# A change to a kernel

A Trainium2 kernel in raw Bass. Each change is traced through the code before it is run; then its result is given, and at the end why.

## The inputs

The reference program's inputs, by name, type and shape:

~~~text
x: float32 [100000, 16]
src: int32 [50000]
dst: int32 [50000]
edge_attr_16: float32 [50000, 16]
L0_gnn_W_msg: float32 [16, 256]
L0_gnn_b_msg: float32 [256]
L0_gnn_W_attn: float32 [16, 256]
L0_gnn_b_attn: float32 [256]
L1_gnn_W1_l: float32 [16, 32]
L1_gnn_b1: float32 [32]
L1_gnn_W1_r: float32 [16, 32]
L1_gnn_W2_l: float32 [32, 16]
L1_gnn_b2: float32 [16]
L1_gnn_W2_r: float32 [32, 16]
~~~

## The kernel

This version passes the check below. Parts that the changes do not touch are left out, as marked.

~~~python
from contextlib import ExitStack
import concourse.bass as bass
from concourse import mybir
import numpy as np
f32 = mybir.dt.float32
bf16 = mybir.dt.bfloat16
i32 = mybir.dt.int32
ALU = mybir.AluOpType
ACT = mybir.ActivationFunctionType
AX = mybir.AxisListType
P = 128
N, E, F = 100000, 50000, 16
HID = 32
CH = F * F
CHUNK = 512
J = CHUNK // P
Q = 2
T = Q * J
ITE = Q * CHUNK
NI = -(-E // ITE)
EP = NI * ITE
NC = EP // CHUNK
EK = F + 1
X_PARTS = (0, 0, 0, 1, 1, 2)
W_PARTS = (0, 1, 2, 0, 1, 0)
NP = len(X_PARTS)
XK = NP * EK
HS = 3 * F
LK = 2 * F
G = P // LK
RW = 3 * F
NK = 32
NT = -(-N // (P * NK))
# ... lines 34 to 39 stand in the diff
EPS = 1.0e-5
class It:
    def __init__(self, use, slot, depth=2):
        self.use, self.slot, self.depth = use, slot, depth
        self.i = depth * use + slot
# ... lines 45 to 60 stand in the diff
def spread(ap, n):
    return ap.unsqueeze(2).broadcast_to([ap.shape[0], ap.shape[1], n])
def gnn_program(nc, x, src, dst, efeat, w_msg, b_msg, w_attn, b_attn, w1l, b1, w1r, w2l, b2, w2r, out):
    meta = nc.dram_tensor("meta", (NC * P, MW), i32).ap()
    keep_d = nc.dram_tensor("keep_d", (1, EP), f32).ap()
    mask_d = nc.dram_tensor("mask_d", (1, EP), f32).ap()
    rc_d = nc.dram_tensor("rc_d", (NI, P, T), f32).ap()
    wide = nc.dram_tensor("wide", ((N + EP) * XW, 1), f32).ap()
    xs_d = nc.dram_tensor("xs_d", (NI, P, T * XW), f32).ap()
    h_d = nc.dram_tensor("h_d", (EP, F), f32).ap()
    f_tab = nc.dram_tensor("f_tab", (EP + P, F), f32).ap()
    a_tab = nc.dram_tensor("a_tab", (EP + P, F), f32).ap()
    node_tab = nc.dram_tensor("node_tab", (N + EP, RW), f32).ap()
# ... lines 74 to 76 left out
    with ExitStack() as ctx:
# ... lines 78 to 81 left out
        gate, pool_gate = sem("gate"), sem("pool_gate")
# ... lines 83 to 97 left out
        edge_softmax(nc, sem, gate, pool_gate, x, efeat, meta_v, xs_d, wide, f_v, mask_d, node_tab,
                     identb, in_sel, out_sum, wam)
        first_hop(nc, sem, gate, pool_gate, xs_d, h_v, a_v, rc_d, f_tab, keep_d, ident)
        second_hop(nc, sem, gate, pool_gate, xs_d, meta_v, h_v, f_v, a_v, rc_d, a_tab, keep_d, node_tab, ident, w1, b1c, w2g)
        node_pass(nc, sem, gate, pool_gate, x, node_tab, out, ident, ones3, w1, b1c, w2n, b2r)
def setup(nc, m_loaded, x, src, dst, meta, keep_d, mask_d, f_tab, a_tab,
# ... lines 104 to 107 left out
    with ExitStack() as ctx:
# ... lines 109 to 126 left out
        metan = sb("metan", [NC, P, 4, J], i32)
# ... lines 128 to 133 left out
        def layer_weights(groups):
            for g in groups:
                lo = g * LK
                yield w1[lo:lo + F, lo:lo + HID], w1r
                yield w1[lo + F:lo + LK, lo:lo + HID], w1l
                yield b1c[lo:lo + HID, :], b1.rearrange("(k o) -> k o", o=1)
                yield w2g[lo:lo + HID, g, :], w2l
                yield w2n[lo:lo + HID, g * F:(g + 1) * F], w2r
        ctx.enter_context(nc.allow_non_contiguous_dma(reason="one edge before and after each chunk"))
        with nc.Block() as block:
            @block.sync
            def _(sp):
# ... lines 146 to 161 left out
            def _(act):
# ... lines 163 to 183 left out
            def _(pool):
# ... lines 185 to 194 left out
            def _(dve):
# ... lines 196 to 212 left out
                nc.vector.tensor_tensor(off[:, :], off[:, :], is_end[:, :], ALU.mult).then_inc(v_prod, 1)
# ... lines 214 to 218 left out
                nc.vector.tensor_scalar(metan[:, :, 3, :], fold(off[:, :]), float(XW), float(N * XW + F), ALU.mult, ALU.add).then_inc(v_out, 1)
# ... lines 220 to 222 left out
                nc.vector.tensor_scalar(mask[:, :], is_end[:, :], -BIG, None, ALU.mult).then_inc(v_out, 1)
# ... lines 224 to 241 left out
        with nc.Block() as block:
            @block.sync
            def _(sp):
                for one in used:
                    sp.sem_clear(one)
def layernorm_sems(sem, tag):
    return {k: sem(f"{tag}_{k}") for k in ("sum", "mean", "cent", "sq", "sqsum", "var", "ln", "rstd", "h")}
def layernorm_steps(nc, dve, s, sm, nm, cc, sq, vs, ve):
    def sum_of(n, rows):
        nc.vector.tensor_reduce(sm, rows, AX.X, ALU.add).then_inc(s["sum"], 1)
    def mean_of(n, rows):
        dve.wait_ge(s["sum"], n)
        nc.vector.tensor_scalar(nm, sm, -1.0 / F, None, ALU.mult).then_inc(s["mean"], 1)
# ... lines 255 to 257 left out
    def square(n, rows):
        dve.wait_ge(s["cent"], n)
        nc.vector.tensor_tensor(sq, cc, cc, ALU.mult).then_inc(s["sq"], 1)
# ... lines 261 to 263 left out
    def variance(n, rows):
        dve.wait_ge(s["sqsum"], n)
        nc.vector.tensor_scalar(ve, vs, 1.0 / F, EPS, ALU.mult, ALU.add).then_inc(s["var"], 1)
# ... lines 267 to 276 left out
def layernorm_out(nc, dve, s, n, h, cc, rs):
    dve.wait_ge(s["rstd"], n)
    nc.vector.scalar_tensor_tensor(h, cc, 0.0, spread(rs, F), ALU.max, ALU.mult).then_inc(s["h"], 1)
def edge_softmax(nc, sem, gate, pool_gate, x, efeat, meta_v, xs_d, wide, f_v, mask_d, node_tab,
                 identb, in_sel, out_sum, wam):
    wide_rows = wide[0:N * XW, :].rearrange("(n f) o -> n (f o)", f=XW)
    NPN = N // NW // PIECES
    wide_v = wide_rows.rearrange("(p c n) f -> c p (n f)", p=NW, c=PIECES)
    x_v = x.rearrange("(p c n) f -> c p (n f)", p=NW, c=PIECES)
    again = [(NI + 1 - k) // 2 for k in range(2)]
    UN = 2 * Q
    ZN = -(-N // (NI * P))
    zero_v = node_tab[0:NI * P * ZN, :].rearrange("(i p a) f -> i p (a f)", p=P, a=ZN)
    ctx = ExitStack()
    with ctx:
# ... lines 292 to 295 left out
        meta_b = sb("meta_b", [P, 2, Q, MW], i32)
        gx = sb("gx", [P, 2, T, XW])
        piece = sb("piece", [NW, 2, NPN, F])
        piece_w = sb("piece_w", [NW, 2, NPN, XW])
        zeros = sb("zeros", [P, ZN * RW])
        xs_b = sb("xs_b", [P, 2, T, XW])
        ef_b = sb("ef_b", [P, 2, T, F])
        left = sb("left", [P, T, F])
# ... lines 304 to 316 left out
        s = sb("s", [P, UN, CHUNK])
        n = sb("n", [P, UN, CHUNK])
        rec = sb("rec", [P, 2, CHUNK])
        ratio = sb("ratio", [P, UN, CHUNK])
        f_b = sb("f_b", [P, 2, Q, J * F])
# ... lines 322 to 324 left out
        p_x = ctx.enter_context(nc.psum_tensor("p_x", [XK, Q, J, P], bf16))
        p_h = ctx.enter_context(nc.psum_tensor("p_h", [HS, Q, J, P], bf16))
        p_fb = ps("p_f", [P, Q, CHUNK])
        p_f = p_fb[:, :, 0:J * F].rearrange("p q (j f) -> p q j f", f=F)
        meta_full, gx_full, xs_stored, pos_done, piece_full, wide_stored, ef_full, xs_full, mask_full, f_stored = (
            [sem(f"{nm}{k}") for k in range(2)] for nm in
            ("meta_full", "gx_full", "xs_stored", "pos_done", "piece_full", "wide_stored", "ef_full", "xs_full",
# ... lines 332 to 340 left out
        p_done, a_done, r_done, s_done, n_done, log_done, rec_done, ratio_done = (
            sem(f"u_{k}") for k in ("p_done", "a_done", "r_done", "s_done", "n_done", "log_done", "rec_done", "ratio_done"))
        f_sum, f_copied = ([sem(f"{k}{q}") for q in range(Q)] for k in ("f_sum", "f_copied"))
        def unit(it, u):
            return it.i * UN + u + 1
        with nc.Block() as block:
            @block.sync
            def _(sp):
                def load_meta(it):
                    sp.dma_start(meta_b[:, it.slot, :, :], meta_v[it.i]).then_inc(meta_full[it.slot], 16)
                def stores(k, uses_before):
                    def body(it, left):
                        real = It(it.use + k, it.slot)
                        sp.wait_ge(gx_full[it.slot], 16 * T * (real.use + 1 + uses_before[it.slot]))
                        if uses_before[0]:
                            sp.wait_ge(xs_full[it.slot], 16 * (real.use + 1))
                        sp.dma_start(xs_d[real.i], gx[:, it.slot, :, :].rearrange("p t f -> p (t f)")).then_inc(xs_stored[it.slot], 16)
                        if left >= 2:
                            load_meta(real.ahead(2))
                    return body
                for k in range(2):
                    load_meta(It(0, k))
                run_loop(sp, EARLY, stores(0, [0, 0]), 2)
                sp.wait_ge(zeros_set, 1)
                for k in range(2):
                    load_meta(It(0, k))
                def zero_and_load(it, left):
                    sp.dma_start(zero_v[it.i], zeros[:, :]).then_inc(zero_stored, 16)
                    if left >= 2:
                        sp.wait_ge(pos_done[it.slot], 16 * T * (it.use + 1))
                        load_meta(it.ahead(2))
                run_loop(sp, NI, zero_and_load, 2)
                for k in range(2):
                    sp.wait_ge(pos_done[(EARLY + k) % 2], 16 * T * again[(EARLY + k) % 2])
                    load_meta(It(EARLY // 2, k))
                run_loop(sp, NI - EARLY, stores(EARLY // 2, [0, 0]), 2)
                for k in range(2):
                    load_meta(It(0, k))
                run_loop(sp, EARLY, stores(0, again), 2)
                for k in range(2):
                    sp.wait_ge(xs_stored[k], 16 * (again[k] + EARLY // 2))
                sp.wait_ge(zero_stored, 16 * NI)
            @block.gpsimd
            def _(pool):
                nc.gpsimd.iota(piece_w[:, :, :, F:XW].bitcast(i32), [[0, 2], [0, NPN], [0, 1]], base=EP, channel_multiplier=1).then_inc(none_set, 1)
# ... lines 386 to 405 stand in the diff
                    pool.wait_ge(meta_full[it.slot], 16 * (it.use + 1 + half))
                    pool.sem_inc(pool_gate, 1)
                    for t in range(T):
                        q, j = t // J, t % J
                        pool.indirect_dma_start(wide, bass.IndirectOffsetOnAxis(ap=meta_b[:, it.slot, q, 3 * J + j:3 * J + j + 1], axis=0),
                                                meta_b[:, it.slot, q, 2 * J + j:2 * J + j + 1].bitcast(f32), None) \
                            .then_inc(pos_done[it.slot], 16)
# ... lines 413 to 420 stand in the diff
            def _(act):
                act.preload_act_table_set("natural_log_exp_and_others")
                efv = edge_view_part(efeat)
                def load(it, partial):
                    k = it.slot
                    ef_q = ef_b[:, k, :, :].rearrange("p (q j) f -> p q (j f)", q=Q)
                    if partial:
                        lastq = E - (NI - 1) * ITE - CHUNK
                        act.dma_start(ef_q[:, 0, :], efeat[E - lastq - CHUNK:E - lastq, :].rearrange("(p j) f -> p (j f)", j=J)).then_inc(ef_full[k], 16)
                        act.dma_start(ef_q[0:lastq // J, 1, :], efeat[E - lastq:E, :].rearrange("(p j) f -> p (j f)", j=J)).then_inc(ef_full[k], 16)
                    else:
                        for q in range(Q):
                            act.dma_start(ef_q[:, q, :], efv[it.i][q]).then_inc(ef_full[k], 16)
                    act.wait_ge(xs_stored[k], 16 * (it.use + 1))
# ... lines 435 to 453 left out
                def x_first(it):
                    act.wait_ge(ef_full[it.slot], 32 * (it.use + 1))
                    if not (type(it.i) is int and it.i < 2):
                        act.wait_ge(tr_done, it.i - 1)
                    x_part(it, 0, ef_b[:, it.slot, :, :], slice(0, 3))
                def x_second(it):
                    act.wait_ge(x_l[0], it.i + 1)
                    x_part(it, 1, left[:, :, :], slice(3, 5))
                def x_third(it):
                    act.wait_ge(x_l[1], it.i + 1)
                    x_part(it, 2, left[:, :, :], slice(5, 6))
                def copy_rows(it):
                    act.wait_ge(tr_done, it.i + 1)
                    if not (type(it.i) is int and it.i < 2):
                        act.wait_ge(w_ready, UN * (it.i - 1))
                    act.activation(xrows[:, it.slot, :, :].rearrange("k q (p j) -> k q j p", j=J), p_x[:, :, :, :], ACT.Copy).then_inc(rows_done, 1)
                    act.activation(hrows[:, it.slot, :, :].rearrange("k q (p j) -> k q j p", j=J), p_h[:, :, :, :], ACT.Copy).then_inc(rows_done, 1)
                def copy_f(it, q):
                    act.wait_ge(f_sum[q], it.i + 1)
                    if q == 0:
                        act.wait_ge(f_stored[it.slot], 16 * it.use)
# ... lines 475 to 486 left out
                def exps(it, u):
# ... lines 488 to 490 left out
                    if not static_first(it, u, 2):
                        act.wait_ge(n_done, c - 2)
# ... lines 493 to 498 left out
                def reciprocal(it, u):
                    c = unit(it, u)
                    act.wait_ge(s_done, c)
                    if not static_first(it, u, 2):
                        act.wait_ge(ratio_done, c - 2)
                    act.activation(rec[:, u % 2, :], s[:, u, :], ACT.Ln).then_inc(log_done, 1)
                    act.wait_ge(log_done, c)
                    act.activation(rec[:, u % 2, :], rec[:, u % 2, :], ACT.Exp, scale=-1.0).then_inc(rec_done, 1)
                load(It(0, 0), False)
                load_mask(It(0, 0))
                load_mask(It(0, 1))
# ... lines 510 to 512 left out
                x_first(It(0, 0))
                x_second(It(0, 0))
                x_third(It(0, 0))
                layernorm_rstd(nc, act, ls, 1, ve[:, :], lnv[:, :], rs[:, :])
                copy_rows(It(0, 0))
                copy_hb(It(0, 0), 0)
                copy_hb(It(0, 0), 1)
                load(It(0, 1), False)
                widen(0)
                def body(it, left_over):
                    nxt = it.ahead(1)
                    if left_over:
                        x_first(nxt)
                    exps(it, 0)
                    if not static_first(it, 0, 1):
                        reciprocal(it.ahead(-1), 3)
                    copy_hb(it, 2)
                    if left_over:
                        x_second(nxt)
                        layernorm_rstd(nc, act, ls, nxt.i + 1, ve[:, :], lnv[:, :], rs[:, :])
                    exps(it, 1)
                    if left_over:
                        x_third(nxt)
                    reciprocal(it, 0)
                    copy_hb(it, 3)
                    if not static_first(it, 0, 1):
                        copy_f(it.ahead(-1), 0)
                    if left_over >= 2:
                        act.wait_ge(x_l[0], nxt.i + 1)
                        act.wait_ge(ls["cent"], nxt.i + 1)
                        load(it.ahead(2), left_over == 2 and type(it.i) is int and it.i == NI - 3)
                    exps(it, 2)
                    reciprocal(it, 1)
                    if left_over:
                        copy_rows(nxt)
                        copy_hb(nxt, 0)
                    exps(it, 3)
                    reciprocal(it, 2)
                    if left_over:
                        copy_hb(nxt, 1)
                    if not static_first(it, 0, 1):
                        store_f(it.ahead(-1))
                    if left_over >= 2:
                        act.wait_ge(w_done, unit(it, 3))
                        load_mask(it.ahead(2))
                    if type(it.i) is int and it.i + 1 < PIECES:
                        widen(it.i + 1)
                run_loop(act, NI, body, 3)
                end = It((NI - 1) // 2, (NI - 1) % 2)
# ... lines 562 to 564 left out
                for k in range(2):
                    act.wait_ge(f_stored[k], 16 * ((NI + 1 - k) // 2))
            @block.tensor
            def _(pe):
                def transposes(it):
# ... lines 570 to 574 left out
                    pe.sem_inc(gate, 1)
                    for t in range(T):
                        nc.tensor.transpose(p_x[:, t // J, t % J, :], xstage[:, k, t, :, :].rearrange("p n f -> p (n f)"), identb[:, :])
                    for t in range(T):
                        last = nc.tensor.transpose(p_h[:, t // J, t % J, :], hstage[:, k, t, :, :].rearrange("p n f -> p (n f)"), identb[:, :])
                    last.then_inc(tr_done, 1)
                def h_product(it, u):
# ... lines 582 to 586 left out
                    pe.sem_inc(gate, 1)
                    nc.tensor.matmul(p_hb[:, u % 2, :], in_sel[:, (u % 2) * P:(u % 2 + 1) * P], hrows[:, it.slot, u // 2, :],
                                     start=True, stop=True).then_inc(hb_ready, 1)
                def products(it, u):
# ... lines 591 to 593 left out
                    pe.sem_inc(gate, 1)
# ... lines 595 to 597 left out
                def sums(it, q):
                    pe.wait_ge(ratio_done, unit(it, 2 * q + 1))
                    if not static_first(it, 0, 1):
                        pe.wait_ge(f_copied[q], it.i)
                    pe.sem_inc(gate, 1)
                    for j in range(J):
                        for half in range(2):
                            last = nc.tensor.matmul(p_f[:, q, j, :], ratio[:, 2 * q + half, j:CHUNK:J], out_sum[:, :],
                                                    start=(half == 0), stop=(half == 1))
                    last.then_inc(f_sum[q], 1)
# ... lines 608 to 611 left out
                def body(it, left_over):
                    nxt = it.ahead(1)
                    products(it, 1)
                    h_product(it, 2)
                    if not static_first(it, 0, 1):
                        sums(it.ahead(-1), 0)
                    products(it, 2)
                    h_product(it, 3)
                    products(it, 3)
                    if left_over:
                        transposes(nxt)
                    if not static_first(it, 0, 1):
                        sums(it.ahead(-1), 1)
                    if left_over:
                        h_product(nxt, 0)
                        products(nxt, 0)
                        h_product(nxt, 1)
                run_loop(pe, NI, body, 3)
                end = It((NI - 1) // 2, (NI - 1) % 2)
# ... lines 631 to 633 left out
            def _(dve):
# ... lines 635 to 647 left out
                def e2_in(it, u):
# ... lines 649 to 654 left out
                    nc.vector.tensor_tensor(e2[:, u % 2, :], p_wa[:, :], hb[:, u % 2, :], ALU.mult).then_inc(e2_done, 1)
                def e1_in(it, u):
                    if not static_first(it, u, 2):
                        dve.wait_ge(n_done, unit(it, u) - 2)
                    nc.vector.tensor_tensor(r[:, u % 2, :], p_wm[:, :], hb[:, u % 2, :], ALU.mult).then_inc(e1_done, 1)
                def max_scan(it, u):
                    c = unit(it, u)
                    lo = u // 2 * CHUNK
                    if u == 0:
                        dve.wait_ge(mask_full[it.slot], 16 * (it.use + 1))
# ... lines 665 to 676 left out
                def weigh(it, u):
# ... lines 678 to 681 left out
                    nc.vector.tensor_tensor(r[:, u % 2, :], r[:, u % 2, :], e2[:, u % 2, :], ALU.mult).then_inc(r_done, 1)
                def s_scan(it, u):
# ... lines 684 to 686 left out
                    if not static_first(it, u, 4):
                        dve.wait_ge(rec_done, c - 4)
                    nc.vector.tensor_tensor_scan(s[:, u, :], a[:, u % 2, :], e2[:, u % 2, :], s[:, (u + 2) % UN, CHUNK - 1:CHUNK], ALU.mult, ALU.add) \
                        .then_inc(s_done, 1)
                def n_scan(it, u):
                    c = unit(it, u)
                    dve.wait_ge(r_done, c)
                    if not static_first(it, u, 4):
                        dve.wait_ge(ratio_done, c - 4)
                    nc.vector.tensor_tensor_scan(n[:, u, :], a[:, u % 2, :], r[:, u % 2, :], n[:, (u + 2) % UN, CHUNK - 1:CHUNK], ALU.mult, ALU.add) \
                        .then_inc(n_done, 1)
# ... lines 698 to 701 left out
                def divide(it, u):
                    c = unit(it, u)
                    dve.wait_ge(rec_done, c)
                    dve.wait_ge(n_done, c)
                    if not static_first(it, 0, 1):
                        dve.wait_ge(f_sum[u // 2], it.i)
                    nc.vector.tensor_tensor(ratio[:, u, :], n[:, u, :], rec[:, u % 2, :], ALU.mult).then_inc(ratio_done, 1)
                ln = layernorm_steps(nc, dve, ls, sm[:, :], nm[:, :], cc[:, :, :], sq[:, :, :], vs[:, :], ve[:, :])
                def stats_first(it):
                    dve.wait_ge(xs_full[it.slot], 16 * (it.use + 1))
# ... lines 712 to 714 left out
                def x_left(it, part):
                    dve.wait_ge(x_p[part], it.i + 1)
                    if part == 0:
                        if not static_first(it, 0, 1):
                            dve.wait_ge(x_p[2], it.i)
                        nc.vector.tensor_tensor(left[:, :, :], ef_b[:, it.slot, :, :], xstage[:, it.slot, :, 0, 0:F], ALU.subtract).then_inc(x_l[0], 1)
                    else:
                        nc.vector.tensor_tensor(left[:, :, :], left[:, :, :], xstage[:, it.slot, :, 3, 0:F], ALU.subtract).then_inc(x_l[1], 1)
                def h_out(it):
                    if not static_first(it, 0, 1):
                        dve.wait_ge(h_p[2], it.i)
                    if not (type(it.i) is int and it.i < 2):
# ... lines 727 to 730 left out
                    nc.vector.tensor_copy(hstage[:, it.slot, :, part, :], hf[:, :, :]).then_inc(h_p[part], 1)
                def h_left(it, part):
                    dve.wait_ge(h_p[part], it.i + 1)
                    nc.vector.tensor_tensor(hf[:, :, :], hf[:, :, :], hstage[:, it.slot, :, part, :], ALU.subtract).then_inc(h_l[part], 1)
                start = It(0, 0)
                x_left(start, 0)
                x_left(start, 1)
                stats_first(start)
                for step in ("mean", "cent", "sq", "sqsum", "var"):
                    ln[step](1, xs_b[:, 0, :, 0:F])
                h_out(start)
                for part in range(3):
# ... lines 743 to 749 stand in the diff
                    started = not static_first(it, 0, 1)
                    e2_in(it, 0)
                    carry(it, 0)
                    e1_in(it, 0)
                    carry(it, 1)
                    max_scan(it, 0)
# ... lines 756 to 763 stand in the diff
                    if started:
                        s_scan(last, 3)
                    if left_over:
                        ln["cent"](c, rows)
                    if started:
                        n_scan(last, 3)
                    if left_over:
                        ln["sq"](c, rows)
                        x_left(nxt, 0)
                        ln["sqsum"](c, rows)
                    e2_in(it, 1)
                    if left_over:
# ... lines 776 to 782 stand in the diff
                        x_left(nxt, 1)
                        h_out(nxt)
                    weigh(it, 0)
                    if left_over:
                        h_part(nxt, 0)
                    s_scan(it, 0)
                    if left_over:
                        h_left(nxt, 0)
                    n_scan(it, 0)
                    if left_over:
                        h_part(nxt, 1)
                    e2_in(it, 2)
                    if left_over:
                        h_left(nxt, 1)
                    e1_in(it, 2)
# ... lines 798 to 817 stand in the diff
class Chunks:
    def __init__(self, view):
        self.view = view
    def __getitem__(self, i):
        return [self.view[i, q] for q in range(Q)]
def row_slice(row, i, parts):
    one = row.rearrange("o (i e) -> (o i) e", e=ITE)[i].rearrange("(o e) -> o e", o=1)
    return one.broadcast_to([parts, ITE])
def first_hop(nc, sem, gate, pool_gate, xs_d, h_v, a_v, rc_d, f_tab, keep_d, ident):
    ctx = ExitStack()
    with ctx:
        def sb(name, shape, dt=f32):
            return ctx.enter_context(nc.sbuf_tensor(name, shape, dt))
        g = sb("h1_g", [P, 2, T, F])
        xs_b = sb("h1_xs", [P, 2, T, XW])
# ... lines 833 to 841 left out
        p_t = ctx.enter_context(nc.psum_tensor("h1_pt", [EK, Q, J, P], f32))
        p_b = ctx.enter_context(nc.psum_tensor("h1_pb", [P, T, EK], f32))
# ... lines 844 to 849 left out
        with nc.Block() as block:
            @block.sync
            def _(sp):
# ... lines 853 to 856 left out
                for k in range(2):
                    load_xs(It(0, k))
                    load_keep(It(0, k))
                def body(it, left_over):
                    if left_over >= 2:
                        sp.wait_ge(g_full[it.slot], 16 * T * (it.use + 1))
                        sp.wait_ge(x1_done, it.i + 1)
                        load_xs(it.ahead(2))
                        sp.wait_ge(acc_done, it.i + 1)
                        load_keep(it.ahead(2))
                run_loop(sp, NI, body, 2)
            @block.gpsimd
            def _(pool):
                def body(it, left):
                    pool.wait_ge(xs_full[it.slot], 16 * (it.use + 1))
                    if not (type(it.i) is int and it.i < 2):
                        pool.wait_ge(x1_done, it.i - 1)
                    pool.sem_inc(pool_gate, 1)
                    for t in range(T):
                        pool.indirect_dma_start(g[:, it.slot, t, :], None, f_tab,
                                                bass.IndirectOffsetOnAxis(ap=xs_b[:, it.slot, t, F:XW].bitcast(i32), axis=0)) \
                            .then_inc(g_full[it.slot], 16)
                run_loop(pool, NI, body, 2)
            @block.scalar
            def _(act):
# ... lines 882 to 885 left out
                def body(it, left_over):
                    layernorm_rstd(nc, act, ls, it.i + 1, ve[:, :], lnv[:, :], rs[:, :])
                    act.wait_ge(tr_done, it.i + 1)
                    if not (type(it.i) is int and it.i < 2):
                        act.wait_ge(acc_done, it.i - 1)
                    for q in range(Q):
                        act.activation(rows[:, it.slot, q * CHUNK:(q + 1) * CHUNK].rearrange("k (p j) -> k j p", j=J), p_t[:, q, :, :], ACT.Copy) \
                            .then_inc(rows_done, 1)
                    for q in range(Q):
                        act.dma_start(h_v2[it.i][q], h_b[:, it.slot, q * J:(q + 1) * J, 0:F]).then_inc(h_stored[it.slot], 16)
                    if not (type(it.i) is int and it.i == 0):
                        store_mean(it.ahead(-1))
                run_loop(act, NI, body, 2)
                store_mean(It((NI - 1) // 2, (NI - 1) % 2))
                for k in range(2):
                    act.wait_ge(h_stored[k], 32 * ((NI + 1 - k) // 2))
                    act.wait_ge(mean_stored[k], 16 * ((NI + 1 - k) // 2))
                    act.wait_ge(rc_stored[k], 16 * ((NI + 1 - k) // 2))
            @block.tensor
            def _(pe):
                def forth(it):
                    pe.wait_ge(ls["h"], it.i + 1)
                    if not (type(it.i) is int and it.i == 0):
                        pe.wait_ge(rows_done, Q * it.i)
                    pe.sem_inc(gate, 1)
                    for t in range(T):
                        last = nc.tensor.transpose(p_t[:, t // J, t % J, :], h_b[:, it.slot, t, :], ident[:, :])
                    last.then_inc(tr_done, 1)
                def back(it):
                    pe.wait_ge(acc_done, it.i + 1)
                    if not (type(it.i) is int and it.i == 0):
                        pe.wait_ge(mean_done, it.i)
                    pe.sem_inc(gate, 1)
                    for t in range(T):
                        q, j = t // J, t % J
                        last = nc.tensor.transpose(p_b[:, t, :], acc[:, it.slot, q * CHUNK + j:(q + 1) * CHUNK:J], ident[0:EK, 0:EK])
                    last.then_inc(bk_done, 1)
                def body(it, left):
                    forth(it)
                    if not (type(it.i) is int and it.i == 0):
                        back(it.ahead(-1))
                run_loop(pe, NI, body, 2)
                back(It((NI - 1) // 2, (NI - 1) % 2))
            @block.vector
            def _(dve):
# ... lines 931 to 933 left out
                def norm(it):
                    c = it.i + 1
                    first = type(it.i) is int and it.i == 0
                    dve.wait_ge(g_full[it.slot], 16 * T * (it.use + 1))
                    dve.wait_ge(xs_full[it.slot], 16 * (it.use + 1))
# ... lines 939 to 943 left out
                def normed(it):
                    dve.wait_ge(h_stored[it.slot], 32 * it.use)
# ... lines 946 to 948 left out
                def scan(it):
                    c = it.i + 1
                    dve.wait_ge(rows_done, Q * c)
                    dve.wait_ge(keep_full[it.slot], 16 * (it.use + 1))
# ... lines 953 to 956 left out
                    nc.vector.tensor_tensor_scan(acc[:, it.slot, :], keep_b[:, it.slot, :], rows[:, it.slot, :],
                                                 acc[:, 1 - it.slot, ITE - 1:ITE], ALU.mult, ALU.add).then_inc(acc_done, 1)
                def means(it):
# ... lines 960 to 962 left out
                    dve.wait_ge(rc_stored[k], 16 * it.use)
# ... lines 964 to 967 left out
                    dve.wait_ge(mean_stored[k], 16 * it.use)
                    nc.vector.tensor_tensor(mean[:, k, :, :], p_b[:, :, 0:F], spread(rc[:, k, :], F), ALU.mult).then_inc(mean_done, 1)
                def body(it, left):
                    norm(it)
                    if not (type(it.i) is int and it.i == 0):
                        scan(it.ahead(-1))
                    normed(it)
                    if not (type(it.i) is int and it.i == 0):
                        means(it.ahead(-1))
                run_loop(dve, NI, body, 2)
                end = It((NI - 1) // 2, (NI - 1) % 2)
# ... lines 979 to 982 left out
def second_hop(nc, sem, gate, pool_gate, xs_d, meta_v, h_v, f_v, a_v, rc_d, a_tab, keep_d, node_tab, ident, w1, b1c, w2g):
    ctx = ExitStack()
    with ctx:
# ... lines 986 to 990 left out
        meta_b = sb("h2_meta", [P, 2, Q, MW], i32)
# ... lines 992 to 1002 left out
        row_full, meta_full, h_full, g_full, keep_full, node_full, rc_full, sent = (
            [sem(f"h2_{n}{k}") for k in range(2)] for n in ("row_full", "meta_full", "h_full", "g_full", "keep_full", "node_full", "rc_full", "sent"))
# ... lines 1005 to 1008 left out
        with nc.Block() as block:
            @block.sync
            def _(sp):
                def load_in(it):
                    k = it.slot
                    sp.dma_start(row_b[:, k, :, :].rearrange("p t f -> p (t f)"), xs_d[it.i]).then_inc(row_full[k], 16)
                    for q in range(Q):
                        sp.dma_start(stage[:, k, q * J:(q + 1) * J, 0:F], hc[it.i][q]).then_inc(h_full[k], 16)
                    sp.dma_start(keep_b[:, k, :], row_slice(keep_d, it.i, F)).then_inc(keep_full[k], 16)
                def load_out(it):
                    k = it.slot
                    sp.dma_start(meta_b[:, k, :, :], meta_v[it.i]).then_inc(meta_full[k], 16)
                    sp.dma_start(rc[:, k, :], rc_d[it.i]).then_inc(rc_full[k], 16)
                    for q in range(Q):
                        sp.dma_start(node_b[:, k, q * J:(q + 1) * J, 0:F], fc[it.i][q]).then_inc(node_full[k], 16)
                        sp.dma_start(node_b[:, k, q * J:(q + 1) * J, F:2 * F], ac[it.i][q]).then_inc(node_full[k], 16)
# ... lines 1025 to 1027 left out
                def body(it, left):
                    if left >= 2:
                        sp.wait_ge(g_full[it.slot], 16 * T * (it.use + 1))
                        sp.wait_ge(tr_done, it.i + 1)
                        sp.wait_ge(acc_done, it.i + 1)
                        load_in(it.ahead(2))
                        sp.wait_ge(sent[it.slot], 16 * T * (it.use + 1))
                        load_out(it.ahead(2))
                run_loop(sp, NI, body, 2)
            @block.gpsimd
            def _(pool):
                def gather(it):
                    k = it.slot
                    pool.wait_ge(row_full[k], 16 * (it.use + 1))
                    if not (type(it.i) is int and it.i < 2):
                        pool.wait_ge(tr_done, it.i - 1)
                    pool.sem_inc(pool_gate, 1)
# ... lines 1045 to 1048 left out
                def scatter(it):
                    k = it.slot
                    pool.wait_ge(meta_full[k], 16 * (it.use + 1))
                    pool.wait_ge(node_full[k], 64 * (it.use + 1))
                    pool.wait_ge(mean_done, it.i + 1)
                    pool.sem_inc(pool_gate, 1)
# ... lines 1055 to 1057 left out
                def body(it, left):
                    gather(it)
                    if not (type(it.i) is int and it.i == 0):
                        scatter(it.ahead(-1))
# ... lines 1062 to 1067 left out
            def _(act):
                def body(it, left):
                    c = it.i + 1
                    first = type(it.i) is int and it.i == 0
                    act.wait_ge(tr_done, c)
                    if not first:
                        act.wait_ge(hid_ready, it.i)
                    act.activation(rows[:, :, :], p_t[:, :, :], ACT.Copy).then_inc(rows_done, 1)
                    act.wait_ge(hid_ready, c)
                    if not first:
                        act.wait_ge(g_ready, it.i)
                    act.activation(hid[:, :, :], p_h[:, :, :], ACT.Relu, bias=b1c[:, :]).then_inc(hid_done, 1)
                run_loop(act, NI, body, 2)
            @block.tensor
            def _(pe):
                def forth(it):
                    c = it.i + 1
                    first = type(it.i) is int and it.i == 0
                    pe.wait_ge(g_full[it.slot], 16 * T * (it.use + 1))
                    pe.wait_ge(h_full[it.slot], 32 * (it.use + 1))
                    if not first:
                        pe.wait_ge(rows_done, it.i)
                    pe.sem_inc(gate, 1)
                    for q in range(Q):
                        last = nc.tensor.transpose(p_t[:, q, :], stage[:, it.slot, q * J:(q + 1) * J, :].rearrange("p j k -> p (j k)"), ident[:, :])
                    last.then_inc(tr_done, 1)
# ... lines 1094 to 1096 left out
                    pe.sem_inc(gate, 1)
# ... lines 1098 to 1101 left out
                    pe.sem_inc(gate, 1)
                    for q in range(Q):
                        for j in range(J):
                            last = nc.tensor.matmul(p_g[:, q, j:CHUNK:J], w2g[:, j, :], hid[:, q, :], start=True, stop=True)
                    last.then_inc(g_ready, 1)
                def back(it):
# ... lines 1108 to 1110 left out
                    pe.sem_inc(gate, 1)
                    for t in range(T):
                        q, j = t // J, t % J
                        last = nc.tensor.transpose(p_b[:, t, :], acc[:, it.slot, q * CHUNK + j:(q + 1) * CHUNK:J], ident[0:F, 0:F])
                    last.then_inc(bk_done, 1)
                pe.wait_ge(cleared, 1)
                def body(it, left):
                    forth(it)
                    back(it)
                run_loop(pe, NI, body, 2)
            @block.vector
            def _(dve):
                nc.vector.memset(acc[:, :, :], 0.0).then_inc(cleared, 1)
                dve.wait_ge(cleared, 1)
                def body(it, left):
                    c = it.i + 1
                    first = type(it.i) is int and it.i == 0
                    dve.wait_ge(g_ready, c)
                    dve.wait_ge(keep_full[it.slot], 16 * (it.use + 1))
                    if not first:
                        dve.wait_ge(acc_done, it.i)
                    nc.vector.tensor_tensor_scan(acc[:, it.slot, :], keep_b[:, it.slot, :], p_g[:, :, :].rearrange("k q e -> k (q e)"),
                                                 acc[:, 1 - it.slot, ITE - 1:ITE], ALU.mult, ALU.add).then_inc(acc_done, 1)
                    dve.wait_ge(bk_done, c)
                    dve.wait_ge(rc_full[it.slot], 16 * (it.use + 1))
                    dve.wait_ge(sent[it.slot], 16 * T * it.use)
                    nc.vector.tensor_tensor(node_b[:, it.slot, :, 2 * F:RW], p_b[:, :, :], spread(rc[:, it.slot, :], F), ALU.mult).then_inc(mean_done, 1)
                run_loop(dve, NI, body, 2)
def node_pass(nc, sem, gate, pool_gate, x, node_tab, out, ident, ones3, w1, b1c, w2n, b2r):
# ... lines 1140 to 1149 left out
    with ctx:
# ... lines 1151 to 1177 left out
        with nc.Block() as block:
            @block.sync
            def _(sp):
# ... lines 1181 to 1197 left out
                def body(it, left):
                    if left >= S:
                        sp.wait_ge(x2_done, it.i + 1)
                        sp.wait_ge(mean_done, it.i + 1)
                        load(it.ahead(S))
                    if at_least(it, 2):
                        store(it.ahead(-2))
# ... lines 1205 to 1210 left out
            def _(pool):
                def body(it, left):
                    c = it.i + 1
                    k = it.slot
                    pool.wait_ge(x_full[k], 16 * (it.use + 1))
                    pool.wait_ge(t_full[k], 16 * (it.use + 1))
                    if at_least(it, S):
                        pool.wait_ge(ls["cent"], c - S)
                    pool.sem_inc(pool_gate, 1)
                    nc.gpsimd.tensor_tensor(x1[:, k, :, :], x_b[:, k, :, :], t_b[:, k, :, 0:F], ALU.add).then_inc(x1_done, 1)
                    pool.wait_ge(x1_done, c)
                    if at_least(it, S):
                        pool.wait_ge(o_done, c - S)
                    pool.sem_inc(pool_gate, 1)
                    nc.gpsimd.tensor_tensor(x2[:, k, :, :], x1[:, k, :, :], t_b[:, k, :, 2 * F:RW], ALU.add).then_inc(x2_done, 1)
                run_loop(pool, NT, body, S, S, S)
            @block.scalar
            def _(act):
                def mean_in(it):
                    k = it.slot
                    act.wait_ge(t_full[k], 16 * (it.use + 1))
# ... lines 1232 to 1244 left out
                def body(it, left):
                    mean_in(it)
                    layernorm_rstd(nc, act, ls, it.i + 1, ve[:, :], lnv[:, :], rs[:, :])
                    if at_least(it, 1):
                        relu(it.ahead(-1))
                    rows_out(it)
# ... lines 1251 to 1253 left out
            def _(pe):
                def turn(it):
# ... lines 1256 to 1259 left out
                    pe.sem_inc(gate, 1)
                    for t in range(KG):
                        last = nc.tensor.transpose(p_t[:, t * P:(t + 1) * P], stage[:, it.slot, t * G:(t + 1) * G, :].rearrange("p g k -> p (g k)"), ident[:, :])
                    last.then_inc(tr_done, 1)
                def hidden(it):
# ... lines 1265 to 1267 left out
                    pe.sem_inc(gate, 1)
                    for t in range(KG * P // CHUNK):
                        cols = slice(t * CHUNK, (t + 1) * CHUNK)
                        last = nc.tensor.matmul(p_h[:, cols], w1[:, :], rows[:, cols], start=True, stop=True)
                    last.then_inc(hid_ready, 1)
                def finish(it):
# ... lines 1274 to 1276 left out
                    pe.sem_inc(gate, 1)
                    nc.tensor.matmul(p_o[:, :, :].rearrange("p k f -> p (k f)"), ones3[:, :], b2r[:, :], start=True, stop=False)
                    for t in range(KG):
                        last = nc.tensor.matmul(p_o[:, t * G:(t + 1) * G, :].rearrange("p g f -> p (g f)"), hid[:, t * P:(t + 1) * P], w2n[:, :],
                                                start=False, stop=(t == KG - 1))
                    last.then_inc(o_ready, 1)
                def body(it, left):
                    turn(it)
                    if at_least(it, 1):
                        finish(it.ahead(-1))
                    hidden(it)
# ... lines 1288 to 1290 left out
            def _(dve):
# ... lines 1292 to 1301 left out
                def add(it):
# ... lines 1303 to 1305 left out
                    dve.wait_ge(stored[k], 16 * it.use)
                    nc.vector.tensor_tensor(o_b[:, k, :, :], p_o[:, :, :], x2[:, k, :, :], ALU.add).then_inc(o_done, 1)
                def body(it, left):
                    stats(it)
                    if at_least(it, 2):
                        add(it.ahead(-2))
                    normed(it)
# ... lines 1313 to 1332 left out
~~~

## The check

Each version is built for the chip and then run in the instruction-level simulator with its race detector on. The run must end, and the outputs must be finite and agree with the reference within bounds. A version can fail by a data race, a semaphore race, a deadlock, NaN or inf, wrong values, a read of memory that it has not written, or a refusal by the build. The simulator fills memory that was never written with NaN and refuses most reads of bytes that still belong to an earlier tile.

## Change 1, to the kernel above

~~~diff
--- before.py
+++ after.py
@@ -34,6 +34,7 @@
 MW = 4 * J
 XW = F + 1
 EARLY = 28
+HANDED = 26
 PIECES = 4
 NW = 125
 BIG = 1.0e30
@@ -45,16 +46,18 @@
     def ahead(self, d):
         more, slot = divmod(self.slot + d, self.depth)
         return It(self.use + more if more else self.use, slot, self.depth)
-def run_loop(eng, total, body, tail, head=3, depth=2):
+def run_loop(eng, total, body, tail, head=3, depth=2, start=0, end=None):
+    end = total if end is None else end
     def nth(n, rounds=0):
         return It(rounds + n // depth, n % depth, depth)
-    loops = (total - head - tail) // depth
-    for n in range(head):
+    loops = (end - start - head - (tail if end == total else 0)) // depth
+    looped = start + head
+    for n in range(start, looped):
         body(nth(n), tail)
     with eng.Fori(0, loops) as k:
-        for n in range(head, head + depth):
+        for n in range(looped, looped + depth):
             body(nth(n, k), tail)
-    for n in range(head + depth * loops, total):
+    for n in range(looped + depth * loops, end):
         body(nth(n), min(tail, total - 1 - n))
 def edge_view(t):
     return t[0:EP, :].rearrange("(i q p j) f -> i p q (j f)", q=Q, p=P, j=J)
@@ -386,20 +389,16 @@
                 nc.gpsimd.memset(zeros[:, :], 0.0).then_inc(zeros_set, 1)
                 nc.gpsimd.memset(gx[:, :, :, :], 0.0).then_inc(gx_set, 1)
                 pool.wait_ge(gx_set, 1)
-                def gathers(k, uses_before, metas_before, table, width):
-                    def body(it, left):
-                        slot = it.slot
-                        use = it.use + k + uses_before[slot]
-                        pool.wait_ge(meta_full[slot], 16 * (it.use + 1 + metas_before[slot]))
-                        pool.wait_ge(xs_stored[slot], 16 * use)
-                        pool.sem_inc(pool_gate, 1)
-                        for t in range(T):
-                            pool.indirect_dma_start(gx[:, slot, t, 0:width], None, table,
-                                                    bass.IndirectOffsetOnAxis(ap=meta_b[:, slot, t // J, t % J:t % J + 1], axis=0)) \
-                                .then_inc(gx_full[slot], 16)
-                    return body
+                def x_alone(it, left):
+                    pool.wait_ge(meta_full[it.slot], 16 * (it.use + 1))
+                    pool.wait_ge(xs_stored[it.slot], 16 * it.use)
+                    pool.sem_inc(pool_gate, 1)
+                    for t in range(T):
+                        pool.indirect_dma_start(gx[:, it.slot, t, 0:F], None, x,
+                                                bass.IndirectOffsetOnAxis(ap=meta_b[:, it.slot, t // J, t % J:t % J + 1], axis=0)) \
+                            .then_inc(gx_full[it.slot], 16)
                 half = EARLY // 2
-                run_loop(pool, EARLY, gathers(0, [0, 0], [0, 0], x, F), 2)
+                run_loop(pool, EARLY, x_alone, 2)
                 for k in range(2):
                     pool.wait_ge(wide_stored[k], 16 * PIECES // 2)
                 def scatter(it, left):
@@ -413,8 +412,43 @@
                 run_loop(pool, NI, scatter, 2)
                 for k in range(2):
                     pool.wait_ge(pos_done[k], 16 * T * again[k])
-                run_loop(pool, NI - EARLY, gathers(half, [0, 0], [half + again[k] for k in range(2)], wide_rows, XW), 2)
-                run_loop(pool, EARLY, gathers(0, again, [2 * again[k] for k in range(2)], wide_rows, XW), 2)
+                def rows_of(real, again_, metas_before):
+                    slot = real.slot
+                    for t in range(T):
+                        if t == 0:
+                            pool.wait_ge(meta_full[slot], 16 * (real.use + 1 + metas_before[slot]))
+                            pool.wait_ge(xs_stored[slot], 16 * (real.use + again_[slot]))
+                            pool.sem_inc(pool_gate, 1)
+                        pool.indirect_dma_start(gx[:, slot, t, :], None, wide_rows,
+                                                bass.IndirectOffsetOnAxis(ap=meta_b[:, slot, t // J, t % J:t % J + 1], axis=0)) \
+                            .then_inc(gx_full[slot], 16)
+                        if t % (T // 2) == T // 2 - 1:
+                            yield
+                def ratio_of(i, u):
+                    c = i * UN + u + 1
+                    pool.wait_ge(rec_done, c)
+                    pool.wait_ge(n_done, c)
+                    pool.wait_ge(f_sum[u // 2], i)
+                    pool.wait_ge(ratio_done, c - 1)
+                    pool.sem_inc(pool_gate, 1)
+                    nc.gpsimd.tensor_tensor(ratio[:, u, :], n[:, u, :], rec[:, u % 2, :], ALU.mult).then_inc(ratio_done, 1)
+                def pair(reals, again_, metas_before, i):
+                    u = 0
+                    for real in reals:
+                        for _ in rows_of(real, again_, metas_before):
+                            if i is not None:
+                                ratio_of(i, u)
+                            u += 1
+                late = [half + again[k] for k in range(2)]
+                twice = [2 * again[k] for k in range(2)]
+                alone = (NI - EARLY) // 2 + half - (NI - HANDED)
+                pair([It(half, 0)], [0, 0], late, None)
+                for k in range(alone):
+                    pair([It(half + k, 1), It(half + k + 1, 0)], [0, 0], late, None)
+                with pool.Fori(0, (NI - EARLY) // 2 - alone) as k:
+                    pair([It(k + half + alone, 1), It(k + half + alone + 1, 0)], [0, 0], late, k + HANDED)
+                with pool.Fori(0, half) as k:
+                    pair([It(k, 0), It(k, 1)], again, twice, k + HANDED + (NI - EARLY) // 2 - alone)
             def static_first(it, u, n):
                 return type(it.i) is int and it.i * UN + u < n
             @block.scalar
@@ -743,7 +777,7 @@
                     h_part(start, part)
                     if part < 2:
                         h_left(start, part)
-                def body(it, left_over):
+                def body(it, left_over, ratios="both"):
                     nxt, last = it.ahead(1), it.ahead(-1)
                     c = nxt.i + 1
                     rows = xs_b[:, nxt.slot, :, 0:F]
@@ -756,8 +790,9 @@
                     if left_over:
                         stats_first(nxt)
                     difference(it, 0)
+                    if started and ratios:
+                        divide(last, 2)
                     if started:
-                        divide(last, 2)
                         weigh(last, 3)
                     if left_over:
                         ln["mean"](c, rows)
@@ -776,7 +811,7 @@
                         ln["var"](c, rows)
                     e1_in(it, 1)
                     max_scan(it, 1)
-                    if started:
+                    if started and ratios:
                         divide(last, 3)
                     difference(it, 1)
                     if left_over:
@@ -798,20 +833,22 @@
                     if left_over:
                         h_part(nxt, 2)
                     max_scan(it, 2)
-                    divide(it, 0)
+                    if ratios == "both":
+                        divide(it, 0)
                     difference(it, 2)
                     back(it, 1)
                     e2_in(it, 3)
                     e1_in(it, 3)
                     max_scan(it, 3)
-                    divide(it, 1)
+                    if ratios == "both":
+                        divide(it, 1)
                     difference(it, 3)
                     back(it, 2)
-                run_loop(dve, NI, body, 3)
+                run_loop(dve, NI, body, 3, end=HANDED)
+                body(It(HANDED // 2, HANDED % 2), 3, "last")
+                run_loop(dve, NI, lambda it, left_over: body(it, left_over, None), 3, start=HANDED + 1)
                 end = It((NI - 1) // 2, (NI - 1) % 2)
                 back(end, 3)
-                divide(end, 2)
-                divide(end, 3)
 def edge_view_part(t):
     whole = E // ITE
     return Chunks(t[0:whole * ITE, :].rearrange("(i q p j) f -> i q p j f", q=Q, p=P, j=J))
~~~

### Trace

**Step 1. The diff, hunk by hunk.**
- Hunk 1 adds the constant `HANDED = 26`.
- Hunk 2 gives `run_loop` the arguments `start` and `end`, and changes its trip counts.
- Hunk 3 replaces `gathers` by `x_alone` for the early x gathers. It touches `meta_full`, `xs_stored`, `gx`, `gx_full`.
- Hunk 4 replaces the two later gather loops by `rows_of`, `ratio_of`, `pair`. It touches the same semaphores plus `rec_done`, `n_done`, `f_sum`, `ratio_done`, and the buffers `ratio`, `n`, `rec`.
- Hunks 5 to 8 give the vector body a `ratios` argument, make its divides conditional, split its loop at 26 and drop the two final divides.

**Step 2. Constants.** ITE = 1024, NI = 49, T = 8, UN = 4, `half` = 14, `again` = [25, 24], NI - EARLY = 21. `alone` = 10 + 14 - 23 = 1.

**Step 3. `run_loop`.** With default arguments, `end == total`, so loops = (total - head - tail)//depth, as before. For `end=HANDED`: loops = (26 - 3)//2 = 11, static 0..2, looped 3..24, static 25 with left min(3, 23) = 3. Next comes `body(It(13, 0), 3, "last")`, iteration 26. For `start=27`: loops = (49 - 27 - 3 - 3)//2 = 8, static 27..29, looped 30..45, static 46..48 with left 2, 1, 0. Every iteration occurs once, and 48 gets left 0. The split is exact.

**Step 4. Who writes each ratio?** Up to iteration 25 the vector body divides units 0 and 1 in its own body, and units 2 and 3 in the next one. Iteration 26 with "last" does `divide(last, 2)` and `divide(last, 3)` for 25, and none of its own, since `ratios == "both"` is false. Vector therefore covers 0..25, which is 104 units. On Pool the first `Fori` runs 10 - 1 = 9 trips with i = 26..34, the second 14 trips with i = 35..48. Each pair has two reals with two yields each (t = 3 and t = 7), so u = 0..3. Coverage is complete.

**Step 5. Do two engines incrementing `ratio_done` race?** The first Pool unit is c = 26·4 + 1 = 105, and it waits for `ratio_done` at 104, vector's total. Each later one waits for c - 1. The order is closed by `pool.wait_ge(ratio_done, c - 1)`. The operands `n`, `rec` and `ratio` are SBUF tensors and f32, so the Pool engine may use them; no PSUM is involved.

**Step 6. Do the indices of the moved gathers cover every row block?** `It(half, 0)` is 28. The one `alone` trip gives `It(14, 1)` = 29 and `It(15, 0)` = 30. The first `Fori` gives `It(k + 15, 1)` = 31 + 2k and `It(k + 16, 0)` = 32 + 2k, up to 47 and 48 at k = 8. The second gives 0..27. All are present in the old order.

**Step 7. `x_alone`.** Old waits with k = 0 and zero offsets were `meta_full` at 16·(use + 1) and `xs_stored` at 16·use. The new ones are the same. Width F and table x also match.

**Step 8. `xs_stored` in `rows_of`.** The old wait was 16·(it.use + k + uses_before). The new one is `16 * (real.use + again_[slot])`. For 28: 16·14 = 224, and sync has stored 14 early blocks in slot 0 by then. For the second phase, slot 0, use 0: 16·25, equal to 14 + 11 stores. Both fit.

**Step 9. `meta_full` in `rows_of`.** The old late loop waited for `16 * (it.use + 1 + metas_before[slot])`, where `it.use` was relative and began at 0, with metas_before = half + again. The new line is `16 * (real.use + 1 + metas_before[slot])`, where `real.use` begins at 14. The value passed is still `late = [half + again[k] for k in range(2)]` = [39, 38]. Is half counted twice? For `pair([It(half, 0)], [0, 0], late, None)` the target is 16·(14 + 1 + 39) = 864.

**Step 10. What can sync give by then?** `load_meta` is the printed incrementer, 16 each. Slot 0:
- Early phase: two starting loads, then `real.ahead(2)` while left ≥ 2, so 14 in slot 0.
- Zero phase: 25 in slot 0, running total 39.
- `load_meta(It(EARLY // 2, k))` adds one: 40, value 640.

Sync then enters `run_loop(sp, NI - EARLY, stores(EARLY // 2, [0, 0]), 2)`. Its first body has real = It(14, 0) and waits `gx_full[0]` ≥ 16·8·(14 + 1) = 1920. Its next load in slot 0 comes only after this wait. Pool's 14 early gathers give `gx_full[0]` = 16·8·14 = 1792. The missing 128 can come only from the gather of 28, which Pool has not issued because it waits for 864 against 640.

**Step 11. Could another line supply the missing 14 loads?** Sync's program is printed in full here, and its remaining loads all follow the blocked wait. The scalar loads go to `ef_full`, `xs_full`, `mask_full` and `piece_full` by their names, and no printed line on another engine increments `meta_full`. The omitted scalar lines include the rest of `load`, but the old waits matched exact counts from sync alone (39 + 1 = 40 for the first late block). Loads elsewhere would contradict that count.

**Step 12. The second phase for comparison.** `twice` = [50, 48], real.use = 0, target 16·51. Loads before it are 14 + 25 + 11 = 50 in slot 0 and 14 + 24 + 10 = 48 in slot 1, so the next is 51 or 49. That offset is right, because there the real use and the relative use are equal. Only the late phase carries the excess of 14.

**Step 13. Interlock of ratios with the softmax.** Had the late gathers run, ratio i = 26 + k would follow the gathers up to 30 + 2k, while the scalar engine's `load(it.ahead(2))` in body i needs row block 28 + k. That interleave would be sound. `reciprocal` waits `ratio_done` at c - 2 and `n_scan` at c - 4, which protect `rec` and `n` against Pool's reads. `sums` waits `ratio_done` of unit 2q + 1, and Pool's wait on `f_sum[u // 2]` at i protects the old ratio columns.

**Step 14. Weighing.** Step 10's cycle does not depend on timing: Pool needs `meta_full[0]` at 864, sync cannot pass 640 until Pool gathers block 28. The scalar engine would then also stop at `xs_stored[0]` for block 28. No data race was found in the printed lines reached before this. The forecast is that the kernel hangs at the first late gather in `edge_softmax`.

Verdict before the run: it deadlocks (chance of passing: 3 in 100).

### Result

The version deadlocked.

~~~text
DeadlockException: Deadlock detected!
simulate(): machine quiescent with 5 timeline(s) still parked — deadlock:
  Core 0: SP waits for PL, PL waits for SP.
  The program has branches, so an instruction said to be still to come may never run.
  Core 0: SP is stuck at I-365 (DMACopy, kernel.py:360): gx_full0 (Sem126) is 1792 and must be >= 1920. PL I-959 (DMACopy, kernel.py:422) would add 16, but comes 2 instructions after I-956, where PL is stuck; 31 more instructions would add to it.
  Core 0: PL is stuck at I-956 (EventSemaphore, just before kernel.py:422): meta_full0 (Sem124) is 640 and must be >= 864. SP I-366 (DMACopy, kernel.py:353) would add 16, but comes 1 instruction after I-365, where SP is stuck; 6 more instructions would add to it.
  Core 0: ACT is stuck at I-8098 (FusedRegOps, just before kernel.py:469): xs_stored0 (Sem128) is 224 and must be >= 240. SP I-365 (DMACopy, kernel.py:360) would add 16, but SP is stuck at it; 7 more instructions would add to it.
  Core 0: DVE is stuck at I-4042 (EventSemaphore, just before kernel.py:716): u_a_done (Sem184) is 106 and must be >= 107. ACT I-1619 (Activation, kernel.py:530) adds 1 on each pass of its loop, and ACT is stuck in that loop at I-8098; 23 more instructions would add to it.
  Core 0: PE is stuck at I-8106 (FusedRegOps, just before kernel.py:622): rows_done (Sem160) is 54 and must be >= 56. ACT I-1710 (Activation, kernel.py:503) adds 1 on each pass of its loop, and ACT is stuck in that loop at I-8098; 9 more instructions would add to it.
~~~

## Trying a fix

Steps 9 and 10 found this: PL stuck with `meta_full0` at 640 against 864, SP with `gx_full0` at 1792 against 1920. `late` must drop its `half`, since `real.use` already starts at 14; `twice` is right as it stands.

~~~diff
--- before.py
+++ after.py
@@ -440,5 +440,5 @@
                                 ratio_of(i, u)
                             u += 1
-                late = [half + again[k] for k in range(2)]
+                late = again
                 twice = [2 * again[k] for k in range(2)]
                 alone = (NI - EARLY) // 2 + half - (NI - HANDED)
~~~

Block 28 now asks for 16·(14 + 1 + 25) = 640 and block 29 for 16·(14 + 1 + 24) = 624, exactly what sync has loaded; later blocks add one load each per slot. The risk is what the hang hid: Pool's ratios were never reached, and vector no longer runs the waits inside its dropped divides. The printed waits on `n_done`, `rec_done`, `ratio_done` and `f_sum` appear to close that order, though left-out lines may rest on a dropped wait. Chance of passing: 85 in 100.

The patched version passed the check.

The pass confirms that `late = again` cures the fault, with no order added and nothing of the change given up: the split gathers and Pool's ratios stay. The run reached those ratios, so the forecast's worry about the waits dropped with the divides did not come true in the simulator. That worry rested on left-out lines. The patched version was not run on a chip. No other printed place needs the same mend.

## Why change 1 failed

An increment placed behind a wait cannot satisfy that wait, directly or through another engine. The rule follows from the program order printed for sync and Pool. Before the change, `it.use` began at 0 in the late loop, so `half` in `metas_before` was what counted the early loads. A chip would hang too: the Trainium skill's "Debugging Trainium Hangs" lists unsatisfiable semaphore waits as a usual cause.

The trace in hindsight. The forecast was right and reached the real cause. Steps 9 and 10 decided it, and the message confirms their numbers. Step 14's remark that the scalar engine would stop at `xs_stored[0]` for block 28 is confirmed too. Step 11 rested partly on left-out scalar lines; the message names a sync load as the next adder to `meta_full0`. Step 13, which called the interleave of ratios and gathers sound, could not be tested by the failing run; the patched version's pass supports it in the simulator only. The trace named no second fault, and none showed.

To carry over. When a loop's relative counter is replaced by the real index, recompute every wait offset that was added to it, and compare the first target after the switch with the increments the other engine can issue before a wait of its own that cannot pass until this target is met.
